# A change to a kernel

A Trainium2 kernel in raw Bass. Each change is traced through the code before it is run; then its result is given, and at the end why.

## The inputs

From the reference program:

~~~python
kernel_name = 'mk_adaln_ffn_d2_seqx_r8_02f81f'
~~~

The reference program's inputs, by name, type and shape:

~~~text
x: float32 [8, 128, 512]
itok_B_0_4: int32 [8]
itok_B_0_15: int32 [8]
L0_cond_weight: float32 [512, 512]
L0_cond_bias: float32 [512]
L0_cond_lora_A: float32 [5, 512, 32]
L0_cond_lora_B: float32 [512, 32]
L0_ffn_route_w: float32 [8, 512]
L0_ffn_A: float32 [8, 16, 512]
L0_ffn_Bw: float32 [8, 512, 16]
L1_cond_W: float32 [512, 512]
L1_cond_lora_A: float32 [16, 512, 16]
L1_cond_lora_B: float32 [16, 16, 512]
L1_ffn_W_base: float32 [512, 512]
L1_ffn_b_base: float32 [512]
L1_ffn_W_router: float32 [8, 512]
L1_ffn_A_stack: float32 [8, 16, 512]
L1_ffn_B_stack: float32 [8, 512, 16]
~~~

## The kernel

This version passes the check below. Parts that the changes do not touch are left out, as marked.

~~~python
from contextlib import ExitStack
import concourse.bass as bass
from concourse import mybir
F32 = mybir.dt.float32
F32R = mybir.dt.float32r
I32 = mybir.dt.int32
U32 = mybir.dt.uint32
ALU = mybir.AluOpType
ACT = mybir.ActivationFunctionType
P = 128
HIGH, LOW = 0, 1
PASSES = ((HIGH, HIGH), (HIGH, LOW), (LOW, HIGH))
def adaln_ffn_kernel(nc, x, label0, label1, w0, bias0, lora_a0, lora_b0, route0, exp_a0, exp_b0,
                     w1, lora_a1, lora_b1, w_base, b_base, route1, exp_a1, exp_b1, out):
    B, S, D = x.shape
    L0, _, R0 = lora_a0.shape
    L1, _, R1 = lora_a1.shape
    E, RE, _ = exp_a0.shape
    KC = D // P
    ER = E * RE
    SIDE = ER + E
    N0 = SIDE + R0
    U0 = R0 + 1
    HB = D // 2
    NB = SIDE + HB
    NCAT = SIDE + D
    WB = R1 + NB + R1
    BR = B * R1
    BLOCKS = ((0, NB), (NB, NCAT))
    PAIRS = B // 2
    SCALE0 = 16 / 32
    SCALE_FFN1 = 32.0 / 16
    assert S == P and ER == P and BR == P and D % P == 0 and R1 == RE
    with ExitStack() as ctx:
        def sb(name, shape, dt=F32):
            return ctx.enter_context(nc.sbuf_tensor(name, shape, dt))
        def sem(name):
            return ctx.enter_context(nc.semaphore(name))
        ident = sb("ident", [P, P])
        diag = sb("diag", [P, NCAT + KC - 1])
        own_batch = sb("own_batch", [P, B])
        expert_no = sb("expert_no", [P, E])
        exp_a0_n = sb("exp_a0_n", [ER, D])
        route0_n = sb("route0_n", [E, D])
        w0_n = sb("w0_n", [P, KC, D])
        lora_b0_n = sb("lora_b0_n", [P, KC, U0])
        bias0_n = sb("bias0_n", [P, KC])
        exp_b0_n = sb("exp_b0_n", [P, E, KC * RE])
        w_base_n = sb("w_base_n", [P, KC, D])
        exp_a1_n = sb("exp_a1_n", [ER, D])
        route1_n = sb("route1_n", [E, D])
        w1_n = sb("w1_n", [P, KC, D])
        exp_b1_n = sb("exp_b1_n", [P, E, KC * RE])
        b_base_all = sb("b_base_all", [P, D])
        labels = sb("labels", [1, 2, B], I32)
        lora_a0_g = sb("lora_a0_g", [P, B, KC, R0])
        lora_a1_g = sb("lora_a1_g", [P, B, KC, R1])
        lora_b1_g = sb("lora_b1_g", [BR, D])
        exp_b0_c = sb("exp_b0_c", [P, KC, ER])
        exp_b1_c = sb("exp_b1_c", [P, KC, ER])
        cat0_t = sb("cat0_t", [P, KC, SIDE])
        m0 = [sb(f"m0_{s}", [P, KC, N0]) for s in range(2)]
        g0 = sb("g0", [U0, SIDE])
        exp_b0_t = [sb(f"exp_b0_t{h}", [ER, KC, P], F32R) for h in range(2)]
        lora_b1_t = [sb(f"lora_b1_t{h}", [P, KC, BR], F32R) for h in range(2)]
        cat1_t = [sb(f"cat1_t{h}", [P, KC, NCAT], F32R) for h in range(2)]
        w1_t = [sb(f"w1_t{h}", [P, 2, KC, P], F32R) for h in range(2)]
        g1 = [sb(f"g1_{h}", [BR, NCAT], F32R) for h in range(2)]
        m1_f = sb("m1_f", [P, 2, NCAT])
        m1_b = [sb(f"m1_b{h}", [P, KC, WB], F32R) for h in range(2)]
# ... lines 71 to 79 stand in the diff
        top0_at = sb("top0_at", [P, 2, 8], U32)
        gate0 = sb("gate0", [P, 2, E])
        gated0 = sb("gated0", [P, 2, ER])
        gated0_t = [sb(f"gated0_t{h}", [ER, 2, P], F32R) for h in range(2)]
        u1 = sb("u1", [P, 2, B, R1])
        u1_t = [sb(f"u1_t{h}", [BR, 2, P], F32R) for h in range(2)]
# ... lines 86 to 97 left out
        bank_x = ctx.enter_context(nc.psum_tensor("bank_x", [P, 512], F32))
        bank_l0 = [ctx.enter_context(nc.psum_tensor(f"bank_l0_{s}", [P, 512], F32)) for s in range(2)]
        bank_small = ctx.enter_context(nc.psum_tensor("bank_small", [P, 512], F32))
        acc = [ctx.enter_context(nc.psum_tensor(f"acc_{s}", [P, 1024], F32)) for s in range(2)]
        banks = [bank_x[:, :], bank_l0[0][:, :], bank_l0[1][:, :], bank_small[:, :],
                 acc[0][:, 0:512], acc[0][:, 512:1024], acc[1][:, 0:512], acc[1][:, 512:1024]]
        U0_T, GATED0_T = N0, N0 + P
# ... lines 105 to 121 stand in the diff
        prep_filled, prep_high, prep_low, m1_low = (sem(n) for n in ("prep_filled", "prep_high", "prep_low", "m1_low"))
        xt_filled, xt_copied, l0_scored, u0_copied, u0t_filled, u0t_copied, l0_ready = (
            sem(n) for n in ("xt_filled", "xt_copied", "l0_scored", "u0_copied", "u0t_filled", "u0t_copied", "l0_ready"))
        gated0_ready, gated0t_filled, gated0t_high, gated0t_low, x1_filled, x1_summed, x1_high, x1_low = (
            sem(n) for n in ("gated0_ready", "gated0t_filled", "gated0t_high", "gated0t_low", "x1_filled", "x1_summed",
                             "x1_high", "x1_low"))
        side_scored, base_scored, u1_copied, u1t_filled, u1t_high, u1t_low, l1_ready = (
            sem(n) for n in ("side_scored", "base_scored", "u1_copied", "u1t_filled", "u1t_high", "u1t_low", "l1_ready"))
# ... lines 130 to 141 stand in the diff
            return prep_low, sum(k not in NOT_ON_DVE for k in range(n + 1))
        def emptied(n):
            return high_of(n) if n in NOT_ON_DVE else low_of(n)
# ... lines 145 to 183 stand in the diff
                sp.wait_ge(stored[side], 16 * PAIRS)
        @block.gpsimd
        def _(pool):
            pool.memset(ident[:, :], 0.0).then_inc(const_step, 1)
            pool.memset(diag[:, :], 0.0).then_inc(const_step, 1)
# ... lines 189 to 198 left out
            pool.affine_select(out=own_batch[:, :], in_=own_batch[:, :], compare_op=ALU.is_ge, fill=0.0, base=R1 - 1,
                               pattern=[[R1, B]], channel_multiplier=-1).then_inc(const_step, 1)
            pool.iota(expert_no[:, :], pattern=[[1, E]], base=0, channel_multiplier=0,
                      allow_small_or_imprecise_dtypes=True).then_inc(const_step, 1)
            pool.memset(u0[:, :, R0:U0], 1.0).then_inc(const_step, 1)
            def split_exp_b(loaded, dst, src):
# ... lines 205 to 216 stand in the diff
            def place_a1(t, side):
                at = A1_AT[side]
                src = lora_a1_g[:, bass.ds(t, 1), :, :].rearrange("p a c r -> p (a c) r")
                pool.tensor_copy(m1_b[HIGH][:, :, at:at + R1], src).then_inc(a1_high, 1)
# ... lines 221 to 229 stand in the diff
                pool.tensor_tensor(m1_b[LOW][:, c, R1:R1 + NB], m1_f[:, c % 2, 0:NB],
                                   m1_b[HIGH][:, c, R1:R1 + NB].bitcast(F32), ALU.subtract).then_inc(m1_low, 1)
                pool.tensor_tensor(m1_a[LOW][:, c, :], m1_f[:, c % 2, NB:NCAT],
                                   m1_a[HIGH][:, c, :].bitcast(F32), ALU.subtract).then_inc(m1_low, 1)
# ... lines 234 to 245 left out
        def _(pe):
            def turn(dst, src, k=P, start=True):
                return pe.matmul(dst, src, ident[0:k, 0:k], start=start, stop=True, is_transpose=True,
                                 skip_group_check=True)
            def products(dst, left, right, start, stop):
                for n, (a, b) in enumerate(PASSES):
                    last = pe.matmul(dst, left[a], right[b], start=start and n == 0, stop=stop and n == 2,
# ... lines 253 to 261 stand in the diff
            for k in range(KC):
                last = turn(bank[:, k * P:(k + 1) * P], exp_a0_n[:, k:D:KC])
            last.then_inc(prep_filled, 1)
            bank = fill(F_ROUTE0)
# ... lines 266 to 279 stand in the diff
                    at = (c - chunks[0]) * SIDE
                    for k in range(KC):
                        last = pe.matmul(bank[:, at:at + SIDE], w0_n[:, k, c:D:KC], cat0_t[:, k, :],
                                         start=k == 0, stop=k == KC - 1, skip_group_check=True)
                if n == F_M0_G0:
                    pe.wait_ge(bias_placed, 1)
                    for k in range(KC):
# ... lines 287 to 361 stand in the diff
                pe.wait_ge(u0_copied, 2 * q + side + 1)
                turn(bank_l0[side][0:U0, U0_T:U0_T + P], u0[:, side, :], start=False).then_inc(u0t_filled, 1)
            def adapt0(q, side):
                pe.wait_ge(u0t_copied, 2 * q + side + 1)
                pe.matmul(bank_l0[side][:, 0:SIDE], u0_t[:, side, :], g0[:, :], start=False, stop=True,
                          skip_group_check=True).then_inc(l0_ready, 1)
            def turn_gated0(q, side):
                pe.wait_ge(gated0_ready, 2 * q + side + 1)
                turn(bank_l0[side][:, GATED0_T:GATED0_T + P], gated0[:, side, :], start=False
                     ).then_inc(gated0t_filled, 1)
            def ffn0(q):
                pe.wait_ge(gated0t_low, 2 * q + 2)
                for r, bank in enumerate((bank_x, bank_l0[0])):
                    for j in range(2):
                        c = 2 * r + j
# ... lines 377 to 411 stand in the diff
                turn(bank_small[:, (2 + side) * P:(3 + side) * P], gated1[:, side, :]).then_inc(gated1t_filled, 1)
            def ffn1(p, side):
                pe.wait_ge(gated1t_low, 2 * p + side + 1)
# ... lines 415 to 516 stand in the diff
            def copy_u0t(q, side):
                act.wait_ge(u0t_filled, 2 * q + side + 1)
                copy(u0_t[:, side, :], bank_l0[side][0:U0, U0_T:U0_T + P]).then_inc(u0t_copied, 1)
            def high_gated0(q, side):
                act.wait_ge(gated0t_filled, 2 * q + side + 1)
# ... lines 522 to 530 stand in the diff
                copy(u1[:, side, :, :], acc[side][:, at:at + R1].unsqueeze(1).to_broadcast([P, B, R1])
                     ).then_inc(u1_copied, 1)
# ... lines 533 to 540 left out
            def high_gated1(p, side):
                act.wait_ge(gated1t_filled, 2 * p + side + 1)
# ... lines 543 to 562 stand in the diff
                    copy_u0(q, 0)
# ... lines 564 to 573 stand in the diff
                    high_gated0(q, 0)
                    high_gated0(q, 1)
# ... lines 576 to 586 stand in the diff
            def finished(ins):
                steps[0] += 1
                ins.then_inc(dve_step, 1)
# ... lines 590 to 631 stand in the diff
                dve.wait_ge(l0_ready, t + 1)
                finished(dve.max(top0[:, side, :], scores))
                finished(dve.max_index(top0_at[:, side, :], top0[:, side, :], scores))
                finished(dve.scalar_tensor_tensor(out=gate0[:, side, :], in0=expert_no[:, :], scalar=top0_at[:, side, 0:1],
                                                  in1=scores, op0=ALU.is_equal, op1=ALU.mult))
                dve.tensor_tensor(gated0[:, side, :].rearrange("p (e r) -> p e r", e=E),
                                  bank_l0[side][:, 0:ER].rearrange("p (e r) -> p e r", e=E),
                                  gate0[:, side, :].unsqueeze(2).to_broadcast([P, E, RE]), ALU.mult
                                  ).then_inc(gated0_ready, 1)
            def low_gated0(q, side):
                dve.wait_ge(gated0t_high, 2 * q + side + 1)
                low(gated0_t[LOW][:, side, :], bank_l0[side][:, GATED0_T:GATED0_T + P], gated0_t[HIGH][:, side, :]
                    ).then_inc(gated0t_low, 1)
            def sum_x1(q, r):
# ... lines 646 to 656 stand in the diff
                dve.scalar_tensor_tensor(out=u1_t[LOW][:, side, :], in0=bank_small[:, side * P:(side + 1) * P],
                                         scalar=own_batch[:, bass.ds(t, 1)], in1=u1_t[HIGH][:, side, :].bitcast(F32),
                                         op0=ALU.mult, op1=ALU.subtract).then_inc(u1t_low, 1)
            def route1(p, side):
# ... lines 661 to 680 left out
            def low_gated1(p, side):
                dve.wait_ge(gated1t_high, 2 * p + side + 1)
                low(gated1_t[LOW][:, side, :], bank_small[:, (2 + side) * P:(3 + side) * P], gated1_t[HIGH][:, side, :]
                    ).then_inc(gated1t_low, 1)
            def sum_y(p, side):
                t = 2 * p + side
                dve.wait_ge(y_filled, t + 1)
                if p > 0:
# ... lines 689 to 725 stand in the diff
def kernel(**inputs):
# ... lines 727 to 740 left out
~~~

## The check

Each version is built for the chip and then run in the instruction-level simulator with its race detector on. The run must end, and the outputs must be finite and agree with the reference within bounds. A version can fail by a data race, a semaphore race, a deadlock, NaN or inf, wrong values, a read of memory that it has not written, or a refusal by the build. The simulator fills memory that was never written with NaN and refuses most reads of bytes that still belong to an earlier tile.

## Change 1, to the kernel above

~~~diff
--- before.py
+++ after.py
@@ -71,9 +71,9 @@
         m1_a = [sb(f"m1_a{h}", [P, KC, HB], F32R) for h in range(2)]
         exp_b1_t = [sb(f"exp_b1_t{h}", [ER, P, KC], F32R) for h in range(2)]
         x_in = sb("x_in", [P, 2, D])
-        x_t = sb("x_t", [P, KC, 2, P])
+        x_t = [sb(f"x_t{i}", [P, KC, 2, P]) for i in range(2)]
         x1_f = sb("x1_f", [P, KC, 2, P])
-        x1_t = [sb(f"x1_t{h}", [P, KC, 2, P], F32R) for h in range(2)]
+        x1_t = [[sb(f"x1_t{i}_{h}", [P, KC, 2, P], F32R) for h in range(2)] for i in range(2)]
         u0 = sb("u0", [P, 2, U0])
         u0_t = sb("u0_t", [U0, 2, P])
         top0 = sb("top0", [P, 2, 8])
@@ -105,17 +105,15 @@
         SIDE_AT = (R1, 0)
         U1_AT = (0, NB)
         A1_AT = (0, R1 + NB)
-        def b_bank(s, a, b):
-            return acc[s][:, a:b]
         def base_part(s):
             at = SIDE_AT[s] + SIDE
             w = 512 - at
             return acc[s][:, at:at + 2 * w].rearrange("p (a b) -> p a b", a=2)[:, :, 0:HB]
         labels_in, x_loaded, a0_gathered, b1_gathered, a1_gathered = (
             sem(n) for n in ("labels_in", "x_loaded", "a0_gathered", "b1_gathered", "a1_gathered"))
-        exp_a0_in, w0_in, lora_b0_in, exp_b0_in = (sem(n) for n in ("exp_a0_in", "w0_in", "lora_b0_in", "exp_b0_in"))
-        w_base_in, exp_a1_in, w1_in, exp_b1_in, b_base_in = (
-            sem(n) for n in ("w_base_in", "exp_a1_in", "w1_in", "exp_b1_in", "b_base_in"))
+        exp_a0_in, lora_b0_in, exp_b0_in, exp_a1_in, exp_b1_in, b_base_in = (
+            sem(n) for n in ("exp_a0_in", "lora_b0_in", "exp_b0_in", "exp_a1_in", "exp_b1_in", "b_base_in"))
+        w0_in, w_base_in, w1_in = ([sem(f"{n}_in_{i}") for i in range(2)] for n in ("w0", "w_base", "w1"))
         const_step, exp_b_split, bias_placed, m0_copied, a0_placed, a1_high, a1_placed = (
             sem(n) for n in ("const_step", "exp_b_split", "bias_placed", "m0_copied", "a0_placed", "a1_high", "a1_placed"))
         stored = [sem(f"stored_{s}") for s in range(2)]
@@ -130,12 +128,15 @@
         below_ready, expo_ready, gated1_ready, gated1t_filled, gated1t_high, gated1t_low, y_filled, y_ready, dve_step = (
             sem(n) for n in ("below_ready", "expo_ready", "gated1_ready", "gated1t_filled", "gated1t_high", "gated1t_low",
                              "y_filled", "y_ready", "dve_step"))
-        (F_A0, F_ROUTE0, F_B0, F_M0, F_M0_G0, F_LORA_B1, F_A1, F_ROUTE1), F_BASE = range(8), 8
-        F_G1, F_B1 = F_BASE + KC, F_BASE + KC + 2
-        F_W1 = [F_B1 + 1] + [F_B1 + 3 * c - 1 for c in range(1, KC)]
-        F_M1 = [F_B1 + 3 * c + 3 for c in range(KC - 1)] + [F_B1 + 3 * KC - 1]
-        FILLS = F_B1 + 1 + 3 * KC
+        F_A0, F_ROUTE0, F_A1, F_ROUTE1, F_M0, F_M0_G0, F_BASE = range(7)
+        F_B0 = F_BASE + KC
+        F_W1 = [F_B0 + 1, F_B0 + 2, F_B0 + 5, F_B0 + 8]
+        F_M1 = [F_B0 + 3, F_B0 + 6, F_B0 + 9, F_B0 + 11]
+        F_LORA_B1 = F_B0 + 13
+        F_B1, F_G1 = F_LORA_B1 + 1, F_LORA_B1 + 2
+        BANK_OF = (4, 5, 6, 7, 3, 1, 4, 5, 6, 7, 3, 4, 5, 6, 7, 3, 4, 5, 3, 6, 7, 4, 5, 3, 6, 7, 6)
         NOT_ON_ACT, NOT_ON_DVE = (F_ROUTE0,), (F_A0, F_M0, F_M0_G0)
+        assert len(BANK_OF) == F_G1 + 2
         def high_of(n):
             return prep_high, sum(k not in NOT_ON_ACT for k in range(n + 1))
         def low_of(n):
@@ -145,39 +146,51 @@
         block = ctx.enter_context(nc.Block())
         @block.sync
         def _(sp):
+            sp.dma_start(exp_a0_n[:, :], exp_a0.rearrange("e r d -> (e r) d")).then_inc(exp_a0_in, 16)
+            sp.dma_start(route0_n[:, :], route0).then_inc(exp_a0_in, 16)
+            w0_rows = w0.rearrange("(p k) i -> p k i", k=KC)
+            for k in range(0, KC, 2):
+                sp.dma_start(w0_n[:, k:k + 2, :], w0_rows[:, k:k + 2, :]).then_inc(w0_in[k // 2], 16)
             sp.dma_start(labels[0:1, 0, :], label0.rearrange("(a n) -> a n", a=1)).then_inc(labels_in, 16)
             sp.dma_start(labels[0:1, 1, :], label1.rearrange("(a n) -> a n", a=1)).then_inc(labels_in, 16)
-            sp.dma_start(exp_a0_n[:, :], exp_a0.rearrange("e r d -> (e r) d")).then_inc(exp_a0_in, 16)
-            sp.dma_start(route0_n[:, :], route0).then_inc(exp_a0_in, 16)
-            sp.dma_start(w0_n[:, :, :], w0.rearrange("(p k) i -> p k i", k=KC)).then_inc(w0_in, 16)
+            sp.dma_start(exp_a1_n[:, :], exp_a1.rearrange("e r d -> (e r) d")).then_inc(exp_a1_in, 16)
+            sp.dma_start(route1_n[:, :], route1).then_inc(exp_a1_in, 16)
             sp.dma_start(bias0_n[:, :], bias0.rearrange("(p k) -> p k", k=KC)).then_inc(lora_b0_in, 16)
             sp.dma_start(lora_b0_n[:, :, 0:R0], lora_b0.rearrange("(p k) r -> p k r", k=KC)).then_inc(lora_b0_in, 16)
+            base_rows = w_base.rearrange("(j p) o -> p j o", p=P)
+            for j in range(0, KC, 2):
+                sp.dma_start(w_base_n[:, j:j + 2, :], base_rows[:, j:j + 2, :]).then_inc(w_base_in[j // 2], 16)
+            sp.dma_start(x_in[:, :, :], x[0:2].rearrange("b s d -> s b d")).then_inc(x_loaded, 16)
             sp.dma_start(exp_b0_n[:, :, :], exp_b0.rearrange("e (p c) r -> p e (c r)", c=KC)).then_inc(exp_b0_in, 16)
-            sp.dma_start(w_base_n[:, :, :], w_base.rearrange("(j p) o -> p j o", p=P)).then_inc(w_base_in, 16)
-            sp.dma_start(exp_a1_n[:, :], exp_a1.rearrange("e r d -> (e r) d")).then_inc(exp_a1_in, 16)
-            sp.dma_start(route1_n[:, :], route1).then_inc(exp_a1_in, 16)
-            sp.dma_start(w1_n[:, :, :], w1.rearrange("(p c) o -> p c o", c=KC)).then_inc(w1_in, 16)
+            w1_rows = w1.rearrange("(p c) o -> p c o", c=KC)
+            for c in range(0, KC, 2):
+                sp.dma_start(w1_n[:, c:c + 2, :], w1_rows[:, c:c + 2, :]).then_inc(w1_in[c // 2], 16)
+            sp.wait_ge(labels_in, 32)
+            _, named0 = nc.values_load_multi_w_load_instructions(
+                labels[0:1, 0, :], engines=(mybir.EngineType.SP,), min_val=0, max_val=L0 - 1)
+            _, named1 = nc.values_load_multi_w_load_instructions(
+                labels[0:1, 1, :], engines=(mybir.EngineType.SP,), min_val=0, max_val=L1 - 1)
+            for b in range(B):
+                sp.dma_start(lora_a0_g[:, b:b + 1, :, :],
+                             lora_a0[bass.ds(named0[b], 1)].rearrange("a (p c) r -> p a c r", c=KC)).then_inc(a0_gathered, 16)
             sp.dma_start(exp_b1_n[:, :, :], exp_b1.rearrange("e (p c) r -> p e (c r)", c=KC)).then_inc(exp_b1_in, 16)
-            sp.dma_start(x_in[:, :, :], x[0:2].rearrange("b s d -> s b d")).then_inc(x_loaded, 16)
+            for b in range(B):
+                sp.dma_start(lora_a1_g[:, b:b + 1, :, :],
+                             lora_a1[bass.ds(named1[b], 1)].rearrange("a (p c) r -> p a c r", c=KC)).then_inc(a1_gathered, 16)
+            for b in range(B):
+                sp.dma_start(lora_b1_g[b * R1:(b + 1) * R1, :],
+                             lora_b1[bass.ds(named1[b], 1)].rearrange("a r o -> (a r) o")).then_inc(b1_gathered, 16)
             sp.dma_start(b_base_all[:, :], b_base.rearrange("(a n) -> a n", a=1).to_broadcast([P, D])).then_inc(b_base_in, 16)
-            sp.wait_ge(labels_in, 32)
-            with sp.Fori(0, B) as b:
-                n = sp.value_load(labels[0:1, 0, bass.ds(b, 1)], min_val=0, max_val=L0 - 1)
-                sp.dma_start(lora_a0_g[:, bass.ds(b, 1), :, :],
-                             lora_a0[bass.ds(n, 1)].rearrange("a (p c) r -> p a c r", c=KC)).then_inc(a0_gathered, 16)
-            for b in range(B):
-                m = sp.value_load(labels[0:1, 1, b:b + 1], min_val=0, max_val=L1 - 1)
-                sp.dma_start(lora_b1_g[b * R1:(b + 1) * R1, :],
-                             lora_b1[bass.ds(m, 1)].rearrange("a r o -> (a r) o")).then_inc(b1_gathered, 16)
-                sp.dma_start(lora_a1_g[:, b:b + 1, :, :],
-                             lora_a1[bass.ds(m, 1)].rearrange("a (p c) r -> p a c r", c=KC)).then_inc(a1_gathered, 16)
             def store(t, side):
                 sp.wait_ge(y_ready, t + 1)
                 sp.dma_start(out[bass.ds(t, 1)].rearrange("b s d -> (b s) d"), y[:, side, :]).then_inc(stored[side], 16)
+            def load_x(q):
+                sp.wait_ge(xt_filled, 2 * q)
+                sp.dma_start(x_in[:, :, :], x[2 * q:2 * q + 2].rearrange("b s d -> s b d")).then_inc(x_loaded, 16)
+            load_x(1)
             for p in range(PAIRS):
-                if p + 1 < PAIRS:
-                    sp.wait_ge(xt_filled, 2 * p + 2)
-                    sp.dma_start(x_in[:, :, :], x[bass.ds(2 * p + 2, 2)].rearrange("b s d -> s b d")).then_inc(x_loaded, 16)
+                if p + 2 < PAIRS:
+                    load_x(p + 2)
                 store(2 * p, 0)
                 store(2 * p + 1, 1)
             for side in range(2):
@@ -205,12 +218,8 @@
                 pool.wait_ge(loaded, 16)
                 pool.tensor_copy(dst[:, :, :].rearrange("p c (e r) -> p c e r", e=E),
                                  src[:, :, :].rearrange("p e (c r) -> p c e r", c=KC)).then_inc(exp_b_split, 1)
-            split_exp_b(exp_b0_in, exp_b0_c, exp_b0_n)
             pool.wait_ge(lora_b0_in, 32)
             pool.tensor_copy(lora_b0_n[:, :, R0:U0], bias0_n[:, :].unsqueeze(2)).then_inc(bias_placed, 1)
-            pool.wait_ge(*high_of(F_M0_G0))
-            pool.tensor_copy(m0[1][:, :, 0:SIDE], m0[0][:, :, 0:SIDE]).then_inc(m0_copied, 1)
-            split_exp_b(exp_b1_in, exp_b1_c, exp_b1_n)
             def place_a0(t, side):
                 pool.tensor_copy(m0[side][:, :, SIDE:N0], lora_a0_g[:, bass.ds(t, 1), :, :].rearrange("p a c r -> p (a c) r")
                                  ).then_inc(a0_placed, 1)
@@ -221,9 +230,11 @@
                 pool.wait_ge(a1_high, t + 1)
                 pool.tensor_tensor(m1_b[LOW][:, :, at:at + R1], src,
                                    m1_b[HIGH][:, :, at:at + R1].bitcast(F32), ALU.subtract).then_inc(a1_placed, 1)
+            split_exp_b(exp_b0_in, exp_b0_c, exp_b0_n)
             pool.wait_ge(a0_gathered, 16 * B)
             place_a0(0, 0)
             place_a0(1, 1)
+            split_exp_b(exp_b1_in, exp_b1_c, exp_b1_n)
             pool.wait_ge(a1_gathered, 16 * B)
             for c in range(KC):
                 pool.wait_ge(*high_of(F_M1[c] + 1))
@@ -253,9 +264,10 @@
                                      skip_group_check=True)
                 return last
             def fill(n):
-                if n >= 8:
-                    pe.wait_ge(*emptied(n - 8))
-                return banks[n % 8]
+                before = [k for k in range(n) if BANK_OF[k] == BANK_OF[n]]
+                if before:
+                    pe.wait_ge(*emptied(before[-1]))
+                return banks[BANK_OF[n]]
             pe.wait_ge(const_step, 4)
             pe.wait_ge(exp_a0_in, 32)
             bank = fill(F_A0)
@@ -266,14 +278,19 @@
             for k in range(KC):
                 last = turn(bank[:, k * E:(k + 1) * E], route0_n[:, k:D:KC], E)
             last.then_inc(prep_filled, 1)
-            pe.wait_ge(exp_b_split, 1)
-            bank = fill(F_B0)
-            for c in range(KC):
-                last = turn(bank[:, c * P:(c + 1) * P], exp_b0_c[:, c, :])
+            pe.wait_ge(exp_a1_in, 32)
+            bank = fill(F_A1)
+            for k in range(KC):
+                last = turn(bank[:, k * P:(k + 1) * P], exp_a1_n[:, k * P:(k + 1) * P])
+            last.then_inc(prep_filled, 1)
+            bank = fill(F_ROUTE1)
+            for k in range(KC):
+                last = turn(bank[:, k * E:(k + 1) * E], route1_n[:, k * P:(k + 1) * P], E)
             last.then_inc(prep_filled, 1)
             pe.wait_ge(*emptied(F_A0))
             pe.wait_ge(*emptied(F_ROUTE0))
-            pe.wait_ge(w0_in, 16)
+            for half in w0_in:
+                pe.wait_ge(half, 16)
             for n, chunks in ((F_M0, range(KC - 1)), (F_M0_G0, range(KC - 1, KC))):
                 bank = fill(n)
                 for c in chunks:
@@ -287,75 +304,63 @@
                         last = pe.matmul(bank[0:U0, SIDE:2 * SIDE], lora_b0_n[:, k, :], cat0_t[:, k, :],
                                          start=k == 0, stop=k == KC - 1, skip_group_check=True)
                 last.then_inc(prep_filled, 1)
-            pe.wait_ge(b1_gathered, 16 * B)
-            bank = fill(F_LORA_B1)
-            for k in range(KC):
-                last = turn(bank[:, k * P:(k + 1) * P], lora_b1_g[:, k * P:(k + 1) * P])
-            last.then_inc(prep_filled, 1)
-            pe.wait_ge(exp_a1_in, 32)
-            bank = fill(F_A1)
-            for k in range(KC):
-                last = turn(bank[:, k * P:(k + 1) * P], exp_a1_n[:, k * P:(k + 1) * P])
-            last.then_inc(prep_filled, 1)
-            bank = fill(F_ROUTE1)
-            for k in range(KC):
-                last = turn(bank[:, k * E:(k + 1) * E], route1_n[:, k * P:(k + 1) * P], E)
-            last.then_inc(prep_filled, 1)
-            pe.wait_ge(w_base_in, 16)
             for j in range(KC):
+                if j % 2 == 0:
+                    pe.wait_ge(w_base_in[j // 2], 16)
                 bank = fill(F_BASE + j)
                 for k in range(KC):
                     last = turn(bank[:, k * P:(k + 1) * P], w_base_n[:, j, k * P:(k + 1) * P])
                 last.then_inc(prep_filled, 1)
-            pe.wait_ge(*emptied(F_BASE + KC - 1))
-            for n, (a, b) in enumerate(BLOCKS):
-                bank = fill(F_G1 + n)
-                for k in range(KC):
-                    last = products(bank[:, 0:b - a], [t[:, k, :] for t in lora_b1_t], [t[:, k, a:b] for t in cat1_t],
-                                    k == 0, k == KC - 1)
+            def turn_exp_b(n, turned, src):
+                pe.wait_ge(exp_b_split, turned)
+                bank = fill(n)
+                for c in range(KC):
+                    last = turn(bank[:, c * P:(c + 1) * P], src[:, c, :])
                 last.then_inc(prep_filled, 1)
-            pe.wait_ge(exp_b_split, 2)
-            bank = fill(F_B1)
-            for c in range(KC):
-                last = turn(bank[:, c * P:(c + 1) * P], exp_b1_c[:, c, :])
-            last.then_inc(prep_filled, 1)
-            pe.wait_ge(w1_in, 16)
             def turn_w1(c):
+                if c % 2 == 0:
+                    pe.wait_ge(w1_in[c // 2], 16)
                 bank = fill(F_W1[c])
                 for k in range(KC):
                     last = turn(bank[:, k * P:(k + 1) * P], w1_n[:, c, k * P:(k + 1) * P])
                 last.then_inc(prep_filled, 1)
-            turn_w1(0)
-            for c in range(KC):
-                if c + 1 < KC:
-                    turn_w1(c + 1)
-                pe.wait_ge(*emptied(F_W1[c]))
+            def multiply_w1(c, n):
+                a, b = BLOCKS[n]
+                if n == 0:
+                    pe.wait_ge(*low_of(F_W1[c]))
+                bank = fill(F_M1[c] + n)
+                for k in range(KC):
+                    last = products(bank[:, 0:b - a], [t[:, c % 2, k, :] for t in w1_t],
+                                    [t[:, k, a:b] for t in cat1_t], k == 0, k == KC - 1)
+                last.then_inc(prep_filled, 1)
+            def multiply_lora_b1():
+                pe.wait_ge(*low_of(F_LORA_B1))
                 for n, (a, b) in enumerate(BLOCKS):
-                    bank = fill(F_M1[c] + n)
+                    bank = fill(F_G1 + n)
                     for k in range(KC):
-                        last = products(bank[:, 0:b - a], [t[:, c % 2, k, :] for t in w1_t],
+                        last = products(bank[:, 0:b - a], [t[:, k, :] for t in lora_b1_t],
                                         [t[:, k, a:b] for t in cat1_t], k == 0, k == KC - 1)
                     last.then_inc(prep_filled, 1)
-            pe.wait_ge(*high_of(FILLS - 1))
-            pe.wait_ge(*low_of(FILLS - 1))
+            bank_xt = (bank_x, bank_l0[1])
             def turn_x(q, side):
                 if side == 0:
                     pe.wait_ge(x_loaded, 16 * (q + 1))
-                    if q > 0:
-                        pe.wait_ge(x1_summed, 2 * q)
-                else:
-                    pe.wait_ge(xt_copied, 2 * q + side)
+                if q > 0:
+                    if side == 0:
+                        pe.wait_ge(x1_summed, 2 * q - 1)
+                    else:
+                        pe.wait_ge(gated0t_low, 2 * q)
                 for c in range(KC):
-                    last = turn(bank_x[:, c * P:(c + 1) * P], x_in[:, side, c:D:KC])
+                    last = turn(bank_xt[side][:, c * P:(c + 1) * P], x_in[:, side, c:D:KC])
                 last.then_inc(xt_filled, 1)
             def score0(q, side):
                 t = 2 * q + side
                 pe.wait_ge(xt_copied, t + 1)
                 pe.wait_ge(a0_placed, t + 1)
-                if q > 0:
-                    pe.wait_ge(x1_summed if side == 0 else gated0t_low, 2 * q)
+                if q > 0 and side == 0:
+                    pe.wait_ge(x1_summed, 2 * q)
                 for c in range(KC):
-                    last = pe.matmul(bank_l0[side][:, 0:N0], x_t[:, c, side, :], m0[side][:, c, :],
+                    last = pe.matmul(bank_l0[side][:, 0:N0], x_t[q % 2][:, c, side, :], m0[side][:, c, :],
                                      start=c == 0, stop=c == KC - 1, skip_group_check=True)
                 last.then_inc(l0_scored, 1)
             def turn_u0(q, side):
@@ -377,35 +382,38 @@
                         last = products(bank[:, j * 2 * P:(j + 1) * 2 * P], [w[:, c, :] for w in exp_b0_t],
                                         [g[:, :, :] for g in gated0_t], True, True)
                     last.then_inc(x1_filled, 1)
-            def side1(p, side):
+            def side1(p, side, chunks):
                 t = 2 * p + side
-                pe.wait_ge(x1_low, 2 * p + 2)
-                pe.wait_ge(a1_placed, t + 1)
-                if p > 0:
-                    pe.wait_ge(y_ready, t - 1)
+                if chunks[0] == 0:
+                    pe.wait_ge(a1_placed, t + 1)
+                    if p > 0:
+                        pe.wait_ge(y_ready, t - 1)
                 a = 0 if side == 0 else R1
-                for c in range(KC):
-                    last = products(b_bank(side, 0, R1 + NB), [v[:, c, side, :] for v in x1_t],
+                for c in chunks:
+                    if side == 0 and c % 2 == 0:
+                        pe.wait_ge(x1_low, 2 * p + c // 2 + 1)
+                    last = products(acc[side][:, 0:R1 + NB], [v[:, c, side, :] for v in x1_t[p % 2]],
                                     [m[:, c, a:a + R1 + NB] for m in m1_b], c == 0, c == KC - 1)
-                last.then_inc(side_scored, 1)
+                if chunks[-1] == KC - 1:
+                    last.then_inc(side_scored, 1)
             def base1(p, side):
                 for c in range(KC):
-                    last = products(acc[side][:, 512:512 + HB], [v[:, c, side, :] for v in x1_t],
-                                    [m[:, c, :] for m in m1_a], c == 0, False)
-                last.then_inc(base_scored, 1)
+                    products(acc[side][:, 512:512 + HB], [v[:, c, side, :] for v in x1_t[p % 2]],
+                             [m[:, c, :] for m in m1_a], c == 0, False)
             def turn_u1(p, side):
                 t = 2 * p + side
                 pe.wait_ge(u1_copied, t + 1)
-                if p > 0 or side > 0:
+                if t > 0:
                     pe.wait_ge(gated1t_low, t)
                 turn(bank_small[:, side * P:(side + 1) * P], u1[:, side, :, :]).then_inc(u1t_filled, 1)
-            def adapt1(p, side):
+            def adapt_side1(p, side):
                 pe.wait_ge(u1t_low, 2 * p + side + 1)
-                left = [u[:, side, :] for u in u1_t]
                 at = SIDE_AT[side]
-                products(b_bank(side, at, at + NB), left, [g[:, 0:NB] for g in g1], False, False)
-                products(acc[side][:, 512:512 + HB], left, [g[:, NB:NCAT] for g in g1], False, False
-                         ).then_inc(l1_ready, 1)
+                products(acc[side][:, at:at + NB], [u[:, side, :] for u in u1_t], [g[:, 0:NB] for g in g1],
+                         False, False).then_inc(l1_ready, 1)
+            def adapt_base1(p, side):
+                products(acc[side][:, 512:512 + HB], [u[:, side, :] for u in u1_t], [g[:, NB:NCAT] for g in g1],
+                         False, False)
             def turn_gated1(p, side):
                 t = 2 * p + side
                 pe.wait_ge(gated1_ready, t + 1)
@@ -415,102 +423,117 @@
                 left = [g[:, side, :] for g in gated1_t]
                 at = SIDE_AT[side] + SIDE
                 wide = [e[:, :, :].rearrange("p a c -> p (a c)") for e in exp_b1_t]
-                products(b_bank(side, at, at + HB), left, [w[:, 0:HB] for w in wide], False, True)
+                products(acc[side][:, at:at + HB], left, [w[:, 0:HB] for w in wide], False, True)
                 products(acc[side][:, 512:512 + HB], left, [w[:, HB:D] for w in wide], False, True
                          ).then_inc(y_filled, 1)
-            pe.wait_ge(m0_copied, 1)
             turn_x(0, 0)
             turn_x(0, 1)
+            turn_exp_b(F_B0, 1, exp_b0_c)
+            turn_w1(0)
+            turn_w1(1)
+            pe.wait_ge(m0_copied, 1)
             score0(0, 0)
+            multiply_w1(0, 0)
             score0(0, 1)
+            multiply_w1(0, 1)
             turn_u0(0, 0)
             turn_u0(0, 1)
+            turn_w1(2)
+            multiply_w1(1, 0)
             adapt0(0, 0)
             adapt0(0, 1)
+            multiply_w1(1, 1)
             turn_gated0(0, 0)
+            turn_w1(3)
+            multiply_w1(2, 0)
             turn_gated0(0, 1)
+            multiply_w1(2, 1)
+            pe.wait_ge(*low_of(F_B0))
             ffn0(0)
+            multiply_w1(3, 0)
+            multiply_w1(3, 1)
+            pe.wait_ge(b1_gathered, 16 * B)
+            bank = fill(F_LORA_B1)
+            for k in range(KC):
+                last = turn(bank[:, k * P:(k + 1) * P], lora_b1_g[:, k * P:(k + 1) * P])
+            last.then_inc(prep_filled, 1)
+            turn_exp_b(F_B1, 2, exp_b1_c)
+            multiply_lora_b1()
             pe.wait_ge(m1_low, 2 * KC)
             for p in range(PAIRS):
                 q = p + 1
                 more = q < PAIRS
-                side1(p, 0)
+                side1(p, 0, range(KC))
                 if more:
                     turn_x(q, 0)
+                    turn_x(q, 1)
+                if p > 0:
+                    turn_gated1(p - 1, 1)
+                    ffn1(p - 1, 1)
+                turn_u1(p, 0)
+                if more:
+                    score0(q, 0)
+                if p == 0:
+                    pe.wait_ge(*low_of(F_G1 + 1))
+                adapt_side1(p, 0)
+                if more:
+                    score0(q, 1)
+                    turn_u0(q, 0)
+                side1(p, 1, range(KC // 2))
+                if more:
+                    turn_u0(q, 1)
+                    adapt0(q, 0)
+                side1(p, 1, range(KC // 2, KC))
+                if more:
+                    adapt0(q, 1)
+                turn_gated1(p, 0)
                 base1(p, 0)
-                if more:
-                    turn_x(q, 1)
-                turn_u1(p, 0)
-                if more:
-                    score0(q, 0)
-                adapt1(p, 0)
-                if more:
-                    score0(q, 1)
-                side1(p, 1)
-                if more:
-                    turn_u0(q, 0)
-                    turn_u0(q, 1)
-                turn_gated1(p, 0)
-                if more:
-                    adapt0(q, 0)
-                    adapt0(q, 1)
+                adapt_base1(p, 0)
+                turn_u1(p, 1)
+                if more:
+                    turn_gated0(q, 0)
+                    turn_gated0(q, 1)
+                ffn1(p, 0)
+                if more:
+                    ffn0(q)
+                adapt_side1(p, 1)
                 base1(p, 1)
-                turn_u1(p, 1)
-                if more:
-                    turn_gated0(q, 0)
-                ffn1(p, 0)
-                if more:
-                    turn_gated0(q, 1)
-                    ffn0(q)
-                adapt1(p, 1)
-                turn_gated1(p, 1)
-                ffn1(p, 1)
+                adapt_base1(p, 1)
+            turn_gated1(PAIRS - 1, 1)
+            ffn1(PAIRS - 1, 1)
         @block.scalar
         def _(act):
             def blocks(n, count, w):
-                return banks[n % 8][:, 0:count * w].rearrange("p (k w) -> p k w", k=count)
+                return banks[BANK_OF[n]][:, 0:count * w].rearrange("p (k w) -> p k w", k=count)
             def copy(dst, src, **more):
                 return act.activation(dst, src, ACT.Copy, **more)
             def filled(n):
                 act.wait_ge(prep_filled, n + 1)
             filled(F_A0)
             copy(cat0_t[:, :, 0:ER], blocks(F_A0, KC, P)).then_inc(prep_high, 1)
-            filled(F_B0)
-            copy(exp_b0_t[HIGH][:, :, :], blocks(F_B0, KC, P)).then_inc(prep_high, 1)
-            filled(F_M0)
-            copy(m0[0][:, 0:KC - 1, 0:SIDE], blocks(F_M0, KC - 1, SIDE)).then_inc(prep_high, 1)
-            filled(F_M0_G0)
-            copy(m0[0][:, KC - 1, 0:SIDE], banks[F_M0_G0][:, 0:SIDE])
-            copy(g0[:, :], banks[F_M0_G0][0:U0, SIDE:2 * SIDE]).then_inc(prep_high, 1)
-            filled(F_LORA_B1)
-            copy(lora_b1_t[HIGH][:, :, :], blocks(F_LORA_B1, KC, P)).then_inc(prep_high, 1)
             filled(F_A1)
             copy(cat1_t[HIGH][:, :, 0:ER], blocks(F_A1, KC, P)).then_inc(prep_high, 1)
             filled(F_ROUTE1)
             copy(cat1_t[HIGH][:, :, ER:SIDE], blocks(F_ROUTE1, KC, E)).then_inc(prep_high, 1)
+            filled(F_M0)
+            copy(m0[0][:, 0:KC - 1, 0:SIDE], blocks(F_M0, KC - 1, SIDE)).then_inc(prep_high, 1)
+            filled(F_M0_G0)
+            copy(m0[0][:, KC - 1, 0:SIDE], banks[BANK_OF[F_M0_G0]][:, 0:SIDE])
+            copy(g0[:, :], banks[BANK_OF[F_M0_G0]][0:U0, SIDE:2 * SIDE]).then_inc(prep_high, 1)
             for j in range(KC):
                 filled(F_BASE + j)
                 copy(cat1_t[HIGH][:, :, SIDE + j * P:SIDE + (j + 1) * P], blocks(F_BASE + j, KC, P)).then_inc(prep_high, 1)
-            for n, (a, b) in enumerate(BLOCKS):
-                filled(F_G1 + n)
-                copy(g1[HIGH][:, a:b], banks[(F_G1 + n) % 8][:, 0:b - a]).then_inc(prep_high, 1)
-            filled(F_B1)
-            copy(exp_b1_t[HIGH][:, :, :].rearrange("p a c -> p c a"), blocks(F_B1, KC, P), scale=SCALE_FFN1
-                 ).then_inc(prep_high, 1)
             def high_w1(c):
                 filled(F_W1[c])
                 copy(w1_t[HIGH][:, c % 2, :, :], blocks(F_W1[c], KC, P)).then_inc(prep_high, 1)
-            high_w1(0)
-            for c in range(KC):
-                if c + 1 < KC:
-                    high_w1(c + 1)
-                act.wait_ge(*low_of(F_M1[c]))
-                copy(m1_b[HIGH][:, c, R1:R1 + NB], m1_f[:, c % 2, 0:NB]).then_inc(prep_high, 1)
-                act.wait_ge(*low_of(F_M1[c] + 1))
-                copy(m1_a[HIGH][:, c, :], m1_f[:, c % 2, NB:NCAT]).then_inc(prep_high, 1)
+            def high_m1(c, n):
+                a, b = BLOCKS[n]
+                act.wait_ge(*low_of(F_M1[c] + n))
+                copy(m1_b[HIGH][:, c, R1:R1 + NB] if n == 0 else m1_a[HIGH][:, c, :], m1_f[:, c % 2, a:b]
+                     ).then_inc(prep_high, 1)
             def copy_xt(q, side):
                 act.wait_ge(xt_filled, 2 * q + side + 1)
-                copy(x_t[:, :, side, :], bank_x[:, :].rearrange("p (c t) -> p c t", c=KC)).then_inc(xt_copied, 1)
+                copy(x_t[q % 2][:, :, side, :], (bank_x, bank_l0[1])[side][:, :].rearrange("p (c t) -> p c t", c=KC)).then_inc(xt_copied, 1)
             def copy_u0(q, side):
                 act.wait_ge(l0_scored, 2 * q + side + 1)
                 copy(u0[:, side, 0:R0], bank_l0[side][:, SIDE:N0], scale=SCALE0).then_inc(u0_copied, 1)
@@ -522,9 +545,7 @@
                 copy(gated0_t[HIGH][:, side, :], bank_l0[side][:, GATED0_T:GATED0_T + P]).then_inc(gated0t_high, 1)
             def high_x1(q, r):
                 act.wait_ge(x1_summed, 2 * q + r + 1)
-                if r == 0 and q > 0:
-                    act.wait_ge(base_scored, 2 * q)
-                copy(x1_t[HIGH][:, 2 * r:2 * r + 2, :, :], x1_f[:, 2 * r:2 * r + 2, :, :]).then_inc(x1_high, 1)
+                copy(x1_t[q % 2][HIGH][:, 2 * r:2 * r + 2, :, :], x1_f[:, 2 * r:2 * r + 2, :, :]).then_inc(x1_high, 1)
             def copy_u1(p, side):
                 act.wait_ge(side_scored, 2 * p + side + 1)
                 at = U1_AT[side]
@@ -543,20 +564,45 @@
                 copy(gated1_t[HIGH][:, side, :], bank_small[:, (2 + side) * P:(3 + side) * P]).then_inc(gated1t_high, 1)
             copy_xt(0, 0)
             copy_xt(0, 1)
+            filled(F_B0)
+            copy(exp_b0_t[HIGH][:, :, :], blocks(F_B0, KC, P)).then_inc(prep_high, 1)
+            high_w1(0)
+            high_w1(1)
             copy_u0(0, 0)
+            high_m1(0, 0)
             copy_u0(0, 1)
+            high_m1(0, 1)
             copy_u0t(0, 0)
             copy_u0t(0, 1)
+            high_w1(2)
+            high_m1(1, 0)
+            high_m1(1, 1)
             high_gated0(0, 0)
+            high_w1(3)
+            high_m1(2, 0)
             high_gated0(0, 1)
+            high_m1(2, 1)
             high_x1(0, 0)
             high_x1(0, 1)
+            high_m1(3, 0)
+            high_m1(3, 1)
+            filled(F_LORA_B1)
+            copy(lora_b1_t[HIGH][:, :, :], blocks(F_LORA_B1, KC, P)).then_inc(prep_high, 1)
+            filled(F_B1)
+            copy(exp_b1_t[HIGH][:, :, :].rearrange("p a c -> p c a"), blocks(F_B1, KC, P), scale=SCALE_FFN1
+                 ).then_inc(prep_high, 1)
+            for n, (a, b) in enumerate(BLOCKS):
+                filled(F_G1 + n)
+                copy(g1[HIGH][:, a:b], banks[BANK_OF[F_G1 + n]][:, 0:b - a]).then_inc(prep_high, 1)
             for p in range(PAIRS):
                 q = p + 1
                 more = q < PAIRS
                 copy_u1(p, 0)
                 if more:
                     copy_xt(q, 0)
+                if p > 0:
+                    high_gated1(p - 1, 1)
+                if more:
                     copy_xt(q, 1)
                 high_u1(p, 0)
                 if more:
@@ -564,10 +610,9 @@
                 exp1(p, 0)
                 if more:
                     copy_u0(q, 1)
-                copy_u1(p, 1)
-                if more:
                     copy_u0t(q, 0)
                     copy_u0t(q, 1)
+                copy_u1(p, 1)
                 high_gated1(p, 0)
                 high_u1(p, 1)
                 if more:
@@ -576,11 +621,11 @@
                     high_x1(q, 0)
                     high_x1(q, 1)
                 exp1(p, 1)
-                high_gated1(p, 1)
+            high_gated1(PAIRS - 1, 1)
         @block.vector
         def _(dve):
             def blocks(n, count, w):
-                return banks[n % 8][:, 0:count * w].rearrange("p (k w) -> p k w", k=count)
+                return banks[BANK_OF[n]][:, 0:count * w].rearrange("p (k w) -> p k w", k=count)
             def low(dst, exact, high):
                 return dve.tensor_tensor(dst, exact, high.bitcast(F32), ALU.subtract)
             steps = [0]
@@ -590,42 +635,30 @@
                 dve.wait_ge(dve_step, steps[0])
             dve.wait_ge(prep_filled, F_ROUTE0 + 1)
             dve.tensor_copy(cat0_t[:, :, ER:SIDE], blocks(F_ROUTE0, KC, E)).then_inc(prep_low, 1)
-            dve.wait_ge(*high_of(F_B0))
-            low(exp_b0_t[LOW][:, :, :], blocks(F_B0, KC, P), exp_b0_t[HIGH][:, :, :]).then_inc(prep_low, 1)
-            dve.wait_ge(*high_of(F_LORA_B1))
-            low(lora_b1_t[LOW][:, :, :], blocks(F_LORA_B1, KC, P), lora_b1_t[HIGH][:, :, :]).then_inc(prep_low, 1)
             dve.wait_ge(*high_of(F_A1))
             low(cat1_t[LOW][:, :, 0:ER], blocks(F_A1, KC, P), cat1_t[HIGH][:, :, 0:ER]).then_inc(prep_low, 1)
             dve.wait_ge(*high_of(F_ROUTE1))
             low(cat1_t[LOW][:, :, ER:SIDE], blocks(F_ROUTE1, KC, E), cat1_t[HIGH][:, :, ER:SIDE]).then_inc(prep_low, 1)
+            dve.wait_ge(*high_of(F_M0_G0))
+            dve.tensor_copy(m0[1][:, :, 0:SIDE], m0[0][:, :, 0:SIDE]).then_inc(m0_copied, 1)
             for j in range(KC):
                 a, b = SIDE + j * P, SIDE + (j + 1) * P
                 dve.wait_ge(*high_of(F_BASE + j))
                 low(cat1_t[LOW][:, :, a:b], blocks(F_BASE + j, KC, P), cat1_t[HIGH][:, :, a:b]).then_inc(prep_low, 1)
-            for n, (a, b) in enumerate(BLOCKS):
-                dve.wait_ge(*high_of(F_G1 + n))
-                low(g1[LOW][:, a:b], banks[(F_G1 + n) % 8][:, 0:b - a], g1[HIGH][:, a:b]).then_inc(prep_low, 1)
-            dve.wait_ge(*high_of(F_B1))
-            dve.scalar_tensor_tensor(out=exp_b1_t[LOW][:, :, :].rearrange("p a c -> p c a"), in0=blocks(F_B1, KC, P),
-                                     scalar=SCALE_FFN1,
-                                     in1=exp_b1_t[HIGH][:, :, :].bitcast(F32).rearrange("p a c -> p c a"),
-                                     op0=ALU.mult, op1=ALU.subtract).then_inc(prep_low, 1)
+            dve.wait_ge(*high_of(F_B0))
+            low(exp_b0_t[LOW][:, :, :], blocks(F_B0, KC, P), exp_b0_t[HIGH][:, :, :]).then_inc(prep_low, 1)
             def low_w1(c):
                 dve.wait_ge(*high_of(F_W1[c]))
                 low(w1_t[LOW][:, c % 2, :, :], blocks(F_W1[c], KC, P), w1_t[HIGH][:, c % 2, :, :]).then_inc(prep_low, 1)
-            dve.wait_ge(const_step, 9)
-            low_w1(0)
-            for c in range(KC):
-                if c + 1 < KC:
-                    low_w1(c + 1)
-                if c >= 2:
+            def sum_m1(c, n):
+                if c >= 2 and n == 0:
                     dve.wait_ge(*high_of(F_M1[c - 2] + 1))
                     dve.wait_ge(m1_low, 2 * (c - 1))
-                for n, (a, b) in enumerate(BLOCKS):
-                    dve.wait_ge(prep_filled, F_M1[c] + n + 1)
-                    at = KC - 1 - c
-                    dve.tensor_tensor(m1_f[:, c % 2, a:b], banks[(F_M1[c] + n) % 8][:, 0:b - a],
-                                      diag[:, at + a:at + b], ALU.add).then_inc(prep_low, 1)
+                a, b = BLOCKS[n]
+                at = KC - 1 - c
+                dve.wait_ge(prep_filled, F_M1[c] + n + 1)
+                dve.tensor_tensor(m1_f[:, c % 2, a:b], banks[BANK_OF[F_M1[c] + n]][:, 0:b - a],
+                                  diag[:, at + a:at + b], ALU.add).then_inc(prep_low, 1)
             def route0(q, side):
                 t = 2 * q + side
                 scores = bank_l0[side][:, ER:SIDE]
@@ -646,11 +679,11 @@
                 dve.wait_ge(x1_filled, 2 * q + r + 1)
                 dve.tensor_tensor(x1_f[:, 2 * r:2 * r + 2, :, :],
                                   (bank_x, bank_l0[0])[r][:, :].rearrange("p (c s t) -> p c s t", c=2, s=2),
-                                  x_t[:, 2 * r:2 * r + 2, :, :], ALU.add).then_inc(x1_summed, 1)
+                                  x_t[q % 2][:, 2 * r:2 * r + 2, :, :], ALU.add).then_inc(x1_summed, 1)
             def low_x1(q, r):
                 dve.wait_ge(x1_high, 2 * q + r + 1)
-                low(x1_t[LOW][:, 2 * r:2 * r + 2, :, :], x1_f[:, 2 * r:2 * r + 2, :, :],
-                    x1_t[HIGH][:, 2 * r:2 * r + 2, :, :]).then_inc(x1_low, 1)
+                low(x1_t[q % 2][LOW][:, 2 * r:2 * r + 2, :, :], x1_f[:, 2 * r:2 * r + 2, :, :],
+                    x1_t[q % 2][HIGH][:, 2 * r:2 * r + 2, :, :]).then_inc(x1_low, 1)
             def low_u1(p, side):
                 t = 2 * p + side
                 dve.wait_ge(u1t_high, t + 1)
@@ -689,37 +722,64 @@
                     dve.wait_ge(stored[side], 16 * p)
                 dve.tensor_tensor(y[:, side, :].rearrange("p (a b) -> p a b", a=2), base_part(side),
                                   b_base_all[:, :].rearrange("p (a b) -> p a b", a=2), ALU.add).then_inc(y_ready, 1)
+            low_w1(0)
+            low_w1(1)
+            dve.wait_ge(const_step, 9)
+            sum_m1(0, 0)
+            sum_m1(0, 1)
+            low_w1(2)
+            sum_m1(1, 0)
             route0(0, 0)
             route0(0, 1)
+            sum_m1(1, 1)
             low_gated0(0, 0)
+            low_w1(3)
+            sum_m1(2, 0)
             low_gated0(0, 1)
+            sum_m1(2, 1)
             sum_x1(0, 0)
             sum_x1(0, 1)
             low_x1(0, 0)
             low_x1(0, 1)
+            sum_m1(3, 0)
+            sum_m1(3, 1)
+            dve.wait_ge(*high_of(F_LORA_B1))
+            low(lora_b1_t[LOW][:, :, :], blocks(F_LORA_B1, KC, P), lora_b1_t[HIGH][:, :, :]).then_inc(prep_low, 1)
+            dve.wait_ge(*high_of(F_B1))
+            dve.scalar_tensor_tensor(out=exp_b1_t[LOW][:, :, :].rearrange("p a c -> p c a"), in0=blocks(F_B1, KC, P),
+                                     scalar=SCALE_FFN1,
+                                     in1=exp_b1_t[HIGH][:, :, :].bitcast(F32).rearrange("p a c -> p c a"),
+                                     op0=ALU.mult, op1=ALU.subtract).then_inc(prep_low, 1)
+            for n, (a, b) in enumerate(BLOCKS):
+                dve.wait_ge(*high_of(F_G1 + n))
+                low(g1[LOW][:, a:b], banks[BANK_OF[F_G1 + n]][:, 0:b - a], g1[HIGH][:, a:b]).then_inc(prep_low, 1)
             dve.wait_ge(b_base_in, 16)
             for p in range(PAIRS):
                 q = p + 1
                 more = q < PAIRS
+                if p > 0:
+                    low_gated1(p - 1, 1)
+                    sum_y(p - 1, 1)
                 low_u1(p, 0)
                 route1(p, 0)
+                if more:
+                    route0(q, 0)
                 low_gated1(p, 0)
                 if more:
-                    route0(q, 0)
                     route0(q, 1)
                 low_u1(p, 1)
                 if more:
                     low_gated0(q, 0)
+                    low_gated0(q, 1)
                 sum_y(p, 0)
                 if more:
-                    low_gated0(q, 1)
                     sum_x1(q, 0)
                     sum_x1(q, 1)
                     low_x1(q, 0)
                     low_x1(q, 1)
                 route1(p, 1)
-                low_gated1(p, 1)
-                sum_y(p, 1)
+            low_gated1(PAIRS - 1, 1)
+            sum_y(PAIRS - 1, 1)
 _INS = ["x", "itok_B_0_4", "itok_B_0_15", "L0_cond_weight", "L0_cond_bias", "L0_cond_lora_A", "L0_cond_lora_B",
         "L0_ffn_route_w", "L0_ffn_A", "L0_ffn_Bw", "L1_cond_W", "L1_cond_lora_A", "L1_cond_lora_B", "L1_ffn_W_base",
         "L1_ffn_b_base", "L1_ffn_W_router", "L1_ffn_A_stack", "L1_ffn_B_stack"]
~~~

### Trace

1. The hunks, in the diff's order.
- Buffers: `x_t` and `x1_t` become two-slot lists.
- Names: `b_bank` is dropped; `w0_in`, `w_base_in` and `w1_in` become semaphore pairs.
- Fills: renumbered, with a `BANK_OF` table.
- SP: DMAs are reordered and split, labels are read by `values_load_multi_w_load_instructions`, and `load_x` is added.
- Pool: the `m0[1]` copy leaves and the `exp_b` splits move.
- PE: `fill` looks up the earlier user of its bank, `turn_x` side 1 uses `bank_l0[1]`, `side1` takes chunks, `adapt1` is split, `base_scored` increments go, and preparation is interleaved with pair 0.
- ACT and DVE: the same interleave; `high_x1` loses its wait, DVE makes the `m0[1]` copy, and the tail of side 1 moves one trip later.

2. Fill numbers, with KC=4 (four w1 fills are listed): A0 0, ROUTE0 1, A1 2, ROUTE1 3, M0 4, M0_G0 5, BASE 6-9, B0 10, W1 11/12/15/18, M1 13-14, 16-17, 19-20, 21-22, LORA_B1 23, B1 24, G1 25-26. `BANK_OF` has 27 entries, so the assert holds.

3. Do the counting semaphores follow that numbering? PE fills 0..9, 10, 11, 12, 13, 14, 15, 16, 17, 18, 19, 20, 21, 22, 23, 24, 25, 26. ACT increments `prep_high` for 0,2,3,4,5,6-9,10,11,12,13,14,15,16,17,18,19,...26. DVE increments `prep_low` for 1,2,3,6-9,10,...26. All three are monotone, and the exclusions match `NOT_ON_ACT` and `NOT_ON_DVE`.

4. Bank reuse in `fill`. Fill 10 (bank 3) waits for fill 4 on ACT; 15 waits for 10; 18 for 15; 23 for 18. Fill 19 (bank 6) waits for low 13, 24 for 19, 26 for 24. A low step follows its high step, so both readers are finished. Banks 0 and 2 get no fill, leaving them free for `turn_x(0, ...)`. Bank 1 has fill 5, and `score0(0,0)` follows `m0_copied`, whose DVE producer waited `high_of(F_M0_G0)`.

5. Handover to the loop. `side1(0,0)` writes bank 4, last filled by 21: `pe.wait_ge(m1_low, 2 * KC)` implies the high and low of 22. Banks 6 and 7 are freed by `pe.wait_ge(*low_of(F_G1 + 1))`, ahead of `side1(0,1)`. Bank 3 is freed by the wait on `low_of(F_LORA_B1)`.

6. `w1_t` has two slots. `high_w1(2)` overwrites slot 0 after `prep_filled` reaches 16, which PE posts after M1 fills 13 and 14; matmuls complete in order. `high_w1(3)` follows 16 and 17 likewise. For `m1_f`, `sum_m1(2,0)` waits `high_of(14)` and `m1_low` 2; `sum_m1(3,0)` waits `high_of(17)` and 4. Both readers are covered.

7. Startup cycle? PE at `turn_u0(0,1)` needs `u0_copied` 2; ACT first needs low 13, which DVE does after fill 13, already issued. PE at `turn_gated0(0,0)` needs route0, behind low 15 and fill 16, both issued. PE at `ffn0(0)` needs `gated0t_low` 2, behind fill 19 and `m1_low` 2. Pool reaches that after the label gathers and high 14, neither depending on `ffn0`. DVE's `sum_m1(2,1)` needs fill 20, issued before `ffn0`. No cycle.

8. Are u0's ones ordered before `turn_u0(0,0)`? DVE waits `const_step` 9, but PE has not yet waited on that DVE work. PE does wait `a0_placed` 1, from Pool's `place_a0(0,0)`, issued after the u0 memset. That copy spans all 128 partitions, and each Q7 core starts an instruction after its share of the prior one, so its completion covers the memset.

9. `m0[1]`: DVE writes columns 0:SIDE while Pool writes SIDE:N0, which are disjoint. The source is covered by `high_of(F_M0_G0)`. `g0` is covered by the same increment.

10. `turn_x(q,0)` waits `x1_summed` 2q-1, that is `sum_x1(q-1,0)`, the last reader of `bank_x`. `turn_x(q,1)` waits `gated0t_low` 2q, the last reader of bank 2. Then `score0(q,1)` waits `xt_copied` 2q+2. Its start flag clears the bits left by the x transposes, so the later `start=False` transpose columns overwrite. For q=1 the values are 1, 2 and 4.

11. Slot WAR. `copy_xt(2,0)` reuses `x_t[0]` behind `x1_summed` 3, while pair 0's sums ended at 2. `high_x1(2,0)` now lacks `base_scored`; it needs `x1_summed` 5, hence `ffn0(2)` in trip 1, and PE issued `base1(0,1)` in trip 0. PE completion order closes it. `x1_f` is rewritten only after DVE's `low_x1(q-1)` has posted `x1_low`, which PE awaits in `side1(q-1,0)` before `ffn0(q)`.

12. Split `adapt1`: `l1_ready` now covers bank 4 or 6 only. The base half is in bank 5 or 7, and only `sum_y` reads it in the printed lines, after `y_filled`. On side 0, `adapt_base1` precedes `ffn1(p,0)`; on side 1, it precedes next trip's `ffn1(p-1,1)`. No PE write touches bank 4 between `l1_ready` and `ffn1`. In the chunked `side1(p,1)`, c=0 starts and c=3 posts; the instructions between use banks 1 and 2.

13. Trip p, middle values p=1, q=2. `side1(1,0)` needs `y_ready` 1 and `x1_low` 3, then 4. `turn_gated1(0,1)` needs `gated1_ready` 2, from trip 0's end. `ffn1(0,1)` needs ACT's `high_gated1(0,1)`, behind only `copy_u1(1,0)` and `copy_xt(2,0)`, both already fed. `side1(1,1)` needs `y_ready` 2, which DVE produces first in its trip. `turn_u1(1,1)` needs `gated1t_low` 3: DVE first runs `route0(2,0)`, fed by `adapt0(2,0)`, issued earlier. `ffn0(2)` needs `low_gated0`, behind `low_u1(1,1)`, also fed. In the last trip the q work vanishes everywhere and the tail runs after the loops on PE, ACT and DVE.

14. SP. `load_x(1)` waits `xt_filled` 2; in trip p, `load_x(p+2)` waits 2p+4, posted early in PE's trip p, before `store(2p,0)`. `turn_x(p+1)` needs a load issued in SP's trip p-1. `x_in` is overwritten only after its transposes. `sum_y(p,side)` needs stores issued in trip p-1. No cycle. The split weight loads cover k, j or c pairs 0-1 and 2-3, and PE waits each half.

15. Bank 3 collisions: `turn_u1(p,0)` follows `ffn1(p-1,1)`, which waited `gated1t_low` 2p; `turn_gated1(p,0)` follows `gated1_ready`, hence `low_u1(p,0)`. Both readers have finished.

16. SBUF grows by 4096 + 8192 bytes. A sum with E=8 and R1=16 is about 183 KB against roughly 208 KiB. Space closes.

17. What stays unseen: Pool's loop, `high_u1`, `exp1` and `route1` bodies are left out, so whether they name `base_scored` or `b_bank` is not visible. The label loader keeps 2B values live on SP; the Trainium skill does not say how many fit.

18. Weighing: no printed line leads to a fault. The riskiest access is `high_x1` overwriting `x1_t[q % 2]` without `base_scored`, closed by `ffn0(q)` being issued after `base1(q-2,1)` and reached through `act.wait_ge(x1_summed, 2 * q + r + 1)`. The residual risk is the label loader. The forecast is a pass.

Verdict before the run: it passes the check (chance of passing: 85 in 100).

### Result

The version passed the check.

## Why change 1 passed

A near version deadlocked:

~~~text
DeadlockException: Deadlock detected!
simulate(): machine quiescent with 33 timeline(s) still parked — deadlock:
  core 0 I-1328: parked on SemWait { wait: SyncWait { sync_type: semaphore, id: 130, ant_name: Some("xt_filled"), wait_mode: sem_ge_imm, wait_value: Some(5), wait_reg: None }, receive_overhead_ns: 8 }
  core 0 I-1570: parked on SemWait { wait: SyncWait { sync_type: semaphore, id: 156, ant_name: Some("gated1t_high"), wait_mode: sem_ge_imm, wait_value: Some(2), wait_reg: None }, receive_overhead_ns: 7 }
[cut]
~~~

From that version to this one:

~~~diff
--- before.py
+++ after.py
@@ -185,8 +185,11 @@
                 sp.wait_ge(y_ready, t + 1)
                 sp.dma_start(out[bass.ds(t, 1)].rearrange("b s d -> (b s) d"), y[:, side, :]).then_inc(stored[side], 16)
+            def load_x(q):
+                sp.wait_ge(xt_filled, 2 * q)
+                sp.dma_start(x_in[:, :, :], x[2 * q:2 * q + 2].rearrange("b s d -> s b d")).then_inc(x_loaded, 16)
+            load_x(1)
             for p in range(PAIRS):
-                if p + 1 < PAIRS:
-                    sp.wait_ge(xt_filled, 2 * p + 2)
-                    sp.dma_start(x_in[:, :, :], x[bass.ds(2 * p + 2, 2)].rearrange("b s d -> s b d")).then_inc(x_loaded, 16)
+                if p + 2 < PAIRS:
+                    load_x(p + 2)
                 store(2 * p, 0)
                 store(2 * p + 1, 1)
~~~

The riskiest place is the SP queue, because the change moves `ffn1(p - 1, 1)` and `sum_y(p - 1, 1)` into trip p. PE now issues `turn_x(q, 0)` and `turn_x(q, 1)` ahead of `turn_gated1(p - 1, 1)` and `ffn1(p - 1, 1)`.

In the near version SP loaded pair p+1 at the head of trip p. In trip 1 that load sat behind trip 0's `store(2 * p + 1, 1)`, which waits `y_ready` 2. That count comes from `sum_y(0, 1)`, after `ffn1(0, 1)`. PE reaches `ffn1(0, 1)` only after `turn_x(2, 0)`, which waits `x_loaded` 48, the very load SP has not issued.

The printed parks fit this ring. `xt_filled` 5 is likely ACT in `copy_xt(2, 0)`, which stands before `high_gated1(0, 1)`. `gated1t_high` 2 is likely DVE in `low_gated1(0, 1)`. The message does not name SP or PE; their places come from the code.

Here `load_x(1)` runs before the loop, and `load_x(p + 2)` precedes the stores of trip p. So `load_x(2)` waits only for `xt_filled` 4, which PE posts in trip 0 before any `ffn1`. The deciding rule comes from the code: SP runs its waits in program order, so a load behind a store's wait cannot feed work that the store needs.

On a chip. No chip run of this version is shown, and a pass in the simulator leaves that open.

The trace in hindsight. The forecast was right. Step 14 decided it: the load for `turn_x(p+1)` is issued before the stores that depend on the work behind it. It closed with "No cycle" without walking the ring through `y_ready`, and step 18 ranked `high_x1` as the riskiest access instead. One phrase in step 14 is false for p = 0: "needs a load issued in SP's trip p-1"; that load is `load_x(1)`, before the loop. Step 4's "A low step follows its high step, so both readers are finished" is false for the M1 fills 13 and 19: there `high_m1` waits for `low_of` and reads `m1_f`, so the bank has one reader, DVE's `sum_m1`, and the wait on the low step still covers it. The "183 KB" of step 16 rests on assumed shapes. Step 17 named left-out bodies and the label loader as open; the pass settles both for the build and simulator only.

To carry over. When a result is moved into the next trip on the compute queues, check on the DMA queue whether the input load that the next trip needs still stands behind a store waiting for that moved result, and walk the ring for trip 1.
